# A change to a kernel

A Trainium2 kernel in raw Bass. Each change is traced through the code before it is run; then its result is given, and at the end why.

## The inputs

The reference program's inputs, by name, type and shape:

~~~text
x: float32 [16, 64, 256]
ctx_2048: float32 [16, 64, 256]
mask_BxS2_bk0: bool [16, 64]
g_xattn: float32 [2]
g_ffn: float32 [2]
L0_xattn_w: float32 [256]
L0_xattn_u: float32 [256]
L0_ffn_w_gate_up: float32 [2048, 256]
L0_ffn_w_proj: float32 [256, 1024]
L1_ffn_weight: float32 [256, 256]
L1_ffn_weight_scale: float32 []
L1_ffn_bias: float32 [256]
~~~

## The kernel

This version passes the check below. Parts that the changes do not touch are left out, as marked.

~~~python
from contextlib import ExitStack
import concourse.bass as bass
from concourse import mybir
from concourse.alu_op_type import AluOpType as ALU
ACT = mybir.ActivationFunctionType
AX_X = mybir.AxisListType.X
F32 = mybir.dt.float32
BF16 = mybir.dt.bfloat16
FP16 = mybir.dt.float16
U16 = mybir.dt.uint16
U8 = mybir.dt.uint8
P = 128
LN_EPS = 1e-5
RMS_EPS = 2.0 ** -23
GROUP = 64
SCALE_MIN = 1e-8
WARM_UP = 32
WEIGHT_CAP = 2.0 ** 59
FP8_MAX = 448.0
FP8_SCALE_MIN = 1e-7
FP8_LEAST_NORMAL = 2.0 ** -6
FP8_MAGIC = 1.5 * 2.0 ** 20
MASKED = 1e30
def gated_blocks(nc, x, ctx_in, mask, g_xattn, g_ffn, w_decay, u_bonus, w_gate_up, w_proj,
                 w_lin, w_lin_scale, b_lin, out):
    B, T, C = x.shape
    H = w_proj.shape[1]
    NTOK = B * T
    TILES = NTOK // P
    CHUNKS = 2
    TPC = TILES // CHUNKS
    CT = TPC * P
    BPC = B // CHUNKS
    CH = C // P
    HT = H // P
    RG = 4
    PAIRS = 6
    PARTS = [(0, TPC, 2), (TPC, TPC // 2, 4), (TPC + TPC // 2, TPC // 2, 6)]
    GU_PAIRS = 4
    assert (C, T, H, CT) == (256, 64, 1024, 512)
    with ExitStack() as ctx:
        def sb(name, shape, dt=F32):
            return ctx.enter_context(nc.sbuf_tensor(name, shape, dt))
        def sem(name):
            return ctx.enter_context(nc.semaphore(name))
        ps = ctx.enter_context(nc.psum_tensor("ps", [P, 8, 512], F32))
# ... lines 47 to 53 left out
        wT = sb("wT", [P, PAIRS, 1024], BF16)
        wabs = sb("wabs", [P, PAIRS, 1024], BF16)
        wscale = sb("wscale", [P, PAIRS, 1024], BF16)
        wmask = sb("wmask", [P, 2, 1024], BF16)
        wsign = sb("wsign", [P, 2, 1024], BF16)
        ident = sb("ident", [P, P])
        group_ones = sb("group_ones", [P, P], BF16)
        group_pick = sb("group_pick", [P, 2], BF16)
        ones_col = sb("ones_col", [P, 1])
# ... lines 63 to 76 left out
        tg = sb("tg", [P, 4])
        dec = sb("dec", [P, CH, CT])
        GR = sb("GR", [P, 2, CHUNKS * CH, BPC, T])
        Gs, R = GR[:, 0, :, :, :], GR[:, 1, :, :, :]
        GV = sb("GV", [P, CHUNKS * CH, BPC, T])
        SV = sb("SV", [P, CHUNKS * CH, CT])
# ... lines 83 to 115 left out
        E = sb("E", [P, TILES, P])
        bias_bc = sb("bias_bc", [P, C])
        bias_g = sb("bias_g", [P, C])
# ... lines 119 to 129 left out
        ET = wp_raw[:, 0, :]
# ... lines 131 to 139 left out
        res = xs
# ... lines 141 to 175 left out
        res_ready = [sem(f"res_ready{i}") for i in range(4)]
# ... lines 177 to 179 left out
        xn_ready = [sem(f"xn_ready{i}") for i in range(4)]
# ... lines 181 to 185 left out
        wsum_ps = sem("wsum_ps")
        wsc_raw = sem("wsc_raw")
# ... lines 188 to 210 left out
        rinv_ready = sem("rinv_ready")
        proj_ps = sem("proj_ps")
        qT_ps = sem("qT_ps")
        qT_ready = sem("qT_ready")
        sc_ps = sem("sc_ps")
        sc_read = sem("sc_read")
        scs_ready = sem("scs_ready")
        E_ready = sem("E_ready")
        ET_ps = sem("ET_ps")
        ET_ready = sem("ET_ready")
        att_ps = sem("att_ps")
        xn3T_ps = sem("xn3T_ps")
        xn3T_ready = sem("xn3T_ready")
        amax_ready = sem("amax_ready")
        amax_done = sem("amax_done")
        wlT_ps = sem("wlT_ps")
        wl_f = sem("wl_f")
        wl_ready = sem("wl_ready")
        resb_ready = sem("resb_ready")
        xq_ready = [sem("xq_ready_dve"), sem("xq_ready_pool")]
        lin_ps = sem("lin_ps")
        fin_ready = sem("fin_ready")
        finv_ready = sem("finv_ready")
        xqb_ready = sem("xqb_ready")
        xqt_ready = sem("xqt_ready")
        out_done = sem("out_done")
        x_t = x.rearrange("b t c -> (b t) c").rearrange("(i p) c -> p i c", p=P)
        ctx_t = ctx_in.rearrange("b t c -> (b t) c").rearrange("(i p) c -> p i c", p=P)
        out_t = out.rearrange("b t c -> (b t) c").rearrange("(i p) c -> p i c", p=P)
        wgu_t = w_gate_up.rearrange("(g r p) c -> g p r c", g=RG, p=P)
        wp_t = w_proj.rearrange("(d p) h -> p d h", p=P)
        wlin_t = w_lin.rearrange("(o p) i -> p o i", p=P)
        mask_t = mask.rearrange("(i two) m -> two i m", two=2)
        ROW_GROUPS = [0, 2, 1, 3]
        POOL_PAIRS = (1, 3, 5)
        def act_scales(p):
            return p + 1 if p == 0 else p
        def by_half(a):
            return a.rearrange("p (c t) -> p c t", c=CH)
        def xqt_block(k):
            return by_half(xqt[:, k, :])
        def xqm_block(k):
            return by_half(xqm[:, k, :])
        def xq_block(k):
            return xq[:, :, 2 * k * P:2 * (k + 1) * P]
        block = ctx.enter_context(nc.Block())
        @block.sync
        def _(sp):
# ... lines 259 to 271 left out
            sp.dma_start(wlin_raw[:, :, :], wlin_t).then_inc(in_wlin, 16)
            sp.dma_start(bias_bc[:, :], b_lin.partition_broadcast(P)).then_inc(in_bias, 16)
            for s in range(2):
                sp.dma_start(mask_u8[64 * s:64 * s + 64, :, :], mask_t[s].partition_broadcast(64)).then_inc(in_mask, 16)
            for k in range(4):
                sp.wait_ge(fin_ready, k + 1)
                sp.dma_start(out_t[:, 2 * k:2 * k + 2, :], res[:, 2 * k:2 * k + 2, :]).then_inc(out_done, 16)
            sp.wait_ge(out_done, 64)
        @block.gpsimd
        def _(pool):
            own = [0]
            def link(ins):
                own[0] += 1
                ins.then_inc(own_p, 1)
                pool.wait_ge(own_p, own[0])
            pool.memset(ident[:, :], 0.0).then_inc(ident_0, 1)
            pool.wait_ge(ident_0, 1)
            pool.affine_select(out=ident[:, :], in_=ident[:, :], compare_op=ALU.not_equal, fill=1.0, base=0,
# ... lines 290 to 299 left out
            pool.memset(dec.rearrange("p c (b t) -> p c b t", t=T)[:, :, :, 0:1], 0.0).then_inc(dec_0, 1)
            def power_and_shift(first, n, count):
                tiles = slice(first, first + n)
                pool.wait_ge(mv_ready[1], count)
                link(pool.tensor_scalar(ve[:, 1, tiles], mv[:, 1, tiles, 1], LN_EPS, 1.0, ALU.add, ALU.mult))
                link(pool.tensor_tensor(rstd[:, 1, tiles], ve[:, 1, tiles], minus_half[:, 0:n], ALU.pow))
                link(pool.tensor_scalar(nmean[:, tiles], mv[:, 1, tiles, 0], -1.0, 0.0, ALU.mult, ALU.add))
                pool.tensor_tensor(shift[:, tiles], nmean[:, tiles], rstd[:, 1, tiles], ALU.mult).then_inc(rstd_ready[1], 1)
            def power(stage, first, n, count):
                tiles = slice(first, first + n)
                pool.wait_ge(mv_ready[stage], count)
                link(pool.tensor_scalar(ve[:, stage, tiles], mv[:, stage, tiles, 1], LN_EPS, 1.0, ALU.add, ALU.mult))
                pool.tensor_tensor(rstd[:, stage, tiles], ve[:, stage, tiles], minus_half[:, 0:n],
                                   ALU.pow).then_inc(rstd_ready[stage], 1)
            def quant_there_0(p):
                b = p % 2
                pool.wait_ge(wsc_ready, p + 1)
                pool.wait_ge(wsum_ps, p + 1)
                if p >= 2:
                    pool.wait_ge(wq_ready, p - 1)
                pool.tensor_tensor(wmask[:, b, :], wscale[:, p, :], wabs[:, p, :], ALU.subtract).then_inc(wdiff_ready, 1)
            def quant_there_1(p):
                b = p % 2
                pool.wait_ge(wmask_ready, POOL_PAIRS.index(p) + 1)
                link(pool.tensor_tensor(wmask[:, b, :], wabs[:, p, :], wmask[:, b, :], ALU.add))
                pool.tensor_tensor(wmask[:, b, :], wmask[:, b, :], wsign[:, b, :], ALU.mult).then_inc(wmag_ready[1], 1)
            def wkv_products(k):
                h, c = k // CH, k % CH
                v = ctxT[:, c, h * CT:(h + 1) * CT].rearrange("p (b t) -> p b t", t=T)
                pool.wait_ge(ctxT_ready, k + 1)
                pool.wait_ge(G_ready, k + 1)
                pool.tensor_tensor(GV[:, k, :, 1:T], Gs[:, k, :, 1:T], v[:, :, 0:T - 1], ALU.mult).then_inc(GV_ready, 1)
            def wkv_out(k):
                pool.wait_ge(Rv_ready, k + 1)
                pool.tensor_tensor(num[:, k, :, :], num[:, k, :, :], SV[:, k, :].rearrange("p (b t) -> p b t", t=T),
                                   ALU.add).then_inc(num_ready, 1)
                pool.wait_ge(num_ready, k + 1)
                pool.wait_ge(inv_ready, k + 1)
                pool.tensor_tensor(y[:, k, :], num[:, k, :, :].rearrange("p b t -> p (b t)"), den[:, k, :],
                                   ALU.mult).then_inc(y_ready, 1)
# ... lines 340 to 342 left out
            for c in range(CH):
                pool.tensor_scalar(dec[:, c, :], dec[:, c, :], decay[:, c:c + 1], 0.0, ALU.mult,
                                   ALU.add).then_inc(dec_ready, 1)
            power(0, TPC, TPC, 2)
            wkv_products(0)
            wkv_products(1)
            wkv_out(0)
            wkv_out(1)
            quant_there_0(1)
            power_and_shift(0, TPC, 1)
            wkv_products(2)
            quant_there_1(1)
            wkv_products(3)
            pool.wait_ge(gmax_ready, 1)
            pool.partition_all_reduce(gmax_all[:, :], gmax[:, :], P, bass.bass_isa.ReduceOp.max).then_inc(gmax_done, 1)
            quant_there_0(3)
            quant_there_1(3)
            pool.wait_ge(in_mask, 32)
            link(pool.tensor_scalar(mask_f[:, :, :], mask_u8[:, :, :], 1.0, 0.0, ALU.mult, ALU.add))
            pool.memset(E[:, :, :], 0.0)
            pool.tensor_scalar(mask_add[:, :, :], mask_f[:, :, :], -1.0, MASKED, ALU.add, ALU.mult).then_inc(const_ready, 1)
            pool.wait_ge(in_bias, 16)
            pool.wait_ge(tg_ready, 1)
            link(pool.tensor_scalar(bias_g[:, :], bias_bc[:, :], tg[:, 3:4], 0.0, ALU.mult, ALU.add))
            def weight_part(n):
                if n == 0:
                    pool.wait_ge(wl_f, 1)
                    ins = pool.tensor_scalar(wl_parts[:, 0, :, :], wl[:, :, :], 1.0, 0.0, ALU.mult, ALU.add)
                elif n == 1:
                    ins = pool.tensor_tensor(wl_res[:, 0, :, :], wl[:, :, :], wl_parts[:, 0, :, :], ALU.subtract)
                elif n == 2:
                    ins = pool.tensor_scalar(wl_parts[:, 1, :, :], wl_res[:, 0, :, :], 1.0, 0.0, ALU.mult, ALU.add)
                else:
                    ins = pool.tensor_tensor(wl_parts[:, 2, :, :], wl_res[:, 0, :, :], wl_parts[:, 1, :, :], ALU.subtract)
                ins.then_inc(wl_ready, 1)
            def sum_squares(h):
                for j in range(HT):
                    pool.wait_ge(sq_ready, h * HT + j + 1)
                    if j == 0:
                        pool.tensor_scalar(sqsum[:, h, :], squares[0], 1.0, 0.0, ALU.mult, ALU.add).then_inc(sqsum_ready, 1)
                    else:
                        pool.wait_ge(sqsum_ready, h * HT + j)
                        pool.tensor_tensor(sqsum[:, h, :], sqsum[:, h, :], squares[j % 4], ALU.add).then_inc(sqsum_ready, 1)
                    if h == 0 and j == 1:
                        wkv_out(2)
                    if h == 0 and j == 2:
                        wkv_out(3)
                        quant_there_0(5)
                    if h == 0 and j == 4:
                        quant_there_1(5)
                    if h == 0 and j == 3:
                        power_and_shift(TPC, TPC, 2)
                    if h == 0 and j >= 4:
                        if j > 4:
                            pool.wait_ge(wl_ready, j - 4)
                        weight_part(j - 4)
                    if h == 1 and j == 1:
                        rms_power(0)
                    if h == 1 and j == 2:
                        power(2, 0, TPC, 1)
            def rms_power(h):
                pool.wait_ge(msq_ready, h + 1)
                pool.tensor_tensor(rinv[:, h, :], msq[:, h, :], minus_half[:, :], ALU.pow).then_inc(rinv_ready, 1)
            def add_bias(q):
                first, n, _ = PARTS[q]
                pool.wait_ge(xn_ready[3], q + 1)
                for i in range(first, first + n):
                    ins = pool.tensor_tensor(res[:, i, :], res[:, i, :], bias_g[:, :], ALU.add)
                ins.then_inc(resb_ready, 1)
            def part_power(stage, q):
                power(stage, PARTS[q][0], PARTS[q][1], q + 1)
            sum_squares(0)
            sum_squares(1)
            rms_power(1)
            part_power(2, 1)
            part_power(2, 2)
            part_power(3, 0)
            add_bias(0)
            part_power(3, 1)
            add_bias(1)
            part_power(3, 2)
            pool.wait_ge(amax_ready, 1)
            pool.partition_all_reduce(amax_all[:, :], amax1[:, :], P, bass.bass_isa.ReduceOp.max).then_inc(amax_done, 1)
            add_bias(2)
            pool.wait_ge(xqt_ready, 2)
            pool.tensor_tensor(xq_block(1), xqt_block(1), xqm_block(1), ALU.subtract).then_inc(xq_ready[1], 1)
        @block.scalar
        def _(act):
            act.dma_start(gates[:, 0:2], g_xattn.partition_broadcast(P)).then_inc(in_gates, 16)
            act.dma_start(gates[:, 2:4], g_ffn.partition_broadcast(P)).then_inc(in_gates, 16)
            act.dma_start(wls[:, :], w_lin_scale.partition_broadcast(P)).then_inc(in_wls, 16)
            act.wait_ge(in_gates, 32)
            act.activation(tg[:, :], gates[:, :], ACT.Tanh).then_inc(tg_ready, 1)
            act.preload_act_table_set("natural_log_exp_and_others")
            act.wait_ge(cols_ready, 1)
            act.activation(decay[:, :], decay_in[:, :], ACT.Exp).then_inc(decay_exp, 1)
            def front_values(h):
                for c in range(CH):
                    act.wait_ge(vT_ready, CH * h + c + 1)
                    act.activation(ctxT[:, c, h * CT:(h + 1) * CT], ps[:, 2 + c, :], ACT.Copy).then_inc(ctxT_ready, 1)
            def front_keys(h):
                if h == 0:
# ... lines 445 to 451 left out
            def invert(k):
                act.wait_ge(den_ready, k + 1)
                act.activation(den[:, k, :], den[:, k, :], ACT.Ln).then_inc(ln_den, 1)
                act.wait_ge(ln_den, k + 1)
                act.activation(den[:, k, :], den[:, k, :], ACT.Exp, scale=-1.0).then_inc(inv_ready, 1)
            def ln_apply(first, n, count):
                act.wait_ge(rstd_ready[1], count)
                for i in range(first, first + n):
                    ins = act.activation(xn[:, i, :], res[:, i, :], ACT.Identity, scale=rstd[:, 1, i:i + 1],
                                         bias=shift[:, i:i + 1])
                ins.then_inc(xn_ready[1], 1)
            def weights_in(p):
                act.wait_ge(wT_ps, p + 1)
                act.activation(wT[:, p, :], ps[:, 4:6, :].rearrange("p a b -> p (a b)"), ACT.Copy).then_inc(wT_ready, 1)
            def scales_in(p):
                act.wait_ge(wsum_ps, p + 1)
                act.activation(wscale[:, p, :], ps[:, 6:8, :].rearrange("p a b -> p (a b)"), ACT.Copy,
                               scale=1.0 / GROUP).then_inc(wsc_raw, 1)
            def xn_high(h):
                for c in range(CH):
                    act.wait_ge(xnT_ps, CH * h + c + 1)
                    act.activation(xhi[:, h, c, :], ps[:, 2 + c, :], ACT.Copy).then_inc(xhi_ready, 1)
# ... lines 474 to 495 left out
            def ffn_front(n):
                b = n % 2
                act.wait_ge(gate_ps, n + 1)
                if n >= 2:
                    act.wait_ge(h_ready, n - 1)
                act.activation(sil[:, b, :], ps[:, 4 + 2 * b, :], ACT.Silu).then_inc(sil_ready, 1)
            def ffn_back(n):
                h, j, b = n // HT, n % HT, n % 2
                act.wait_ge(h_ready, n + 1)
                act.activation(hhi[:, h, j, :], hbuf[:, b, :], ACT.Copy).then_inc(hhi_ready, 1)
                if n >= 4:
                    act.wait_ge(sqsum_ready, n - 3)
                act.activation(squares[n % 4], hbuf[:, b, :], ACT.Square).then_inc(sq_ready, 1)
            def columns(q):
                first, n, bank = PARTS[q]
                return slice(first * P, (first + n) * P), n * P, bank
            def q_in(q):
                cols, n, bank = columns(q)
                for c in range(CH):
                    act.wait_ge(qT_ps, CH * q + c + 1)
                    act.activation(qT[:, c, cols], ps[:, bank + c, 0:n], ACT.Copy).then_inc(qT_ready, 1)
            for n in range(CHUNKS * HT):
                ffn_front(n)
# ... lines 519 to 527 left out
            def softmax_exp(q):
                first, n, _ = PARTS[q]
                act.wait_ge(scs_ready, q + 1)
                for s in range(2):
                    r = slice(64 * s, 64 * s + 64)
                    act.activation(E[r, first:first + n, 64 * s:64 * s + 64], scs[r, first:first + n, :],
                                   ACT.Exp).then_inc(E_ready, 1)
            def attn_in(q):
                cols, n, bank = columns(q)
                act.wait_ge(ET_ps, q + 1)
                act.activation(ET[:, cols], ps[:, bank + 1, 0:n], ACT.Copy).then_inc(ET_ready, 1)
            def xn3_in(q):
                cols, n, bank = columns(q)
                for c in range(CH):
                    act.wait_ge(xn3T_ps, CH * q + c + 1)
                    act.activation(xn3T[:, c, cols], ps[:, bank + c, 0:n], ACT.Copy).then_inc(xn3T_ready, 1)
            softmax_exp(0)
            attn_in(0)
            q_in(1)
            q_in(2)
            softmax_exp(1)
            softmax_exp(2)
            xn3_in(0)
            attn_in(1)
            attn_in(2)
            xn3_in(1)
            xn3_in(2)
            act.wait_ge(xn3T_ready, len(PARTS) * CH)
            act.wait_ge(finv_ready, 1)
            for k in range(4):
                act.activation(by_half(xqe[:, k, :]), xn3T[:, :, 2 * k * P:2 * (k + 1) * P], ACT.Copy,
                               scale=finv[:, 0:1]).then_inc(xqb_ready, 1)
            for k in range(4):
                act.wait_ge(lin_ps, k + 1)
                act.activation(res[:, 2 * k:2 * k + 2, :].rearrange("p i c -> p (i c)"), ps[:, k, :], ACT.Copy).then_inc(fin_ready, 1)
        @block.tensor
        def _(pe):
            def front_values(h):
                pe.wait_ge(in_ctx[h], 16)
                for c in range(CH):
                    if h > 0:
                        pe.wait_ge(ctxT_ready, CH * (h - 1) + c + 1)
                    for i in range(TPC):
                        t = pe.transpose(ps[:, 2 + c, i * P:(i + 1) * P],
                                         ctx_sb[:, h * TPC + i, c * P:(c + 1) * P], ident[:, :])
                    t.then_inc(vT_ready, 1)
            def front_keys(h):
                pe.wait_ge(xn_ready[0], h + 1)
                if h == 0:
                    pe.wait_ge(guard_rows, 5)
                    pe.wait_ge(const_ready, 1)
                for c in range(CH):
                    if h > 0:
                        pe.wait_ge(R_ready, CH * (h - 1) + c + 1)
                    for i in range(TPC):
                        pe.matmul(ps[:, c, i * P:(i + 1) * P], xn[:, h * TPC + i, c * P:(c + 1) * P], ident[:, :],
                                  start=(i == 0), stop=False, skip_group_check=True)
                    for part in range(3):
                        mm = pe.matmul(ps[:, c, :], ngparts[0:1, part, c * P:(c + 1) * P], t_row[0:1, :],
                                       start=False, stop=(part == 2), skip_group_check=True)
                    mm.then_inc(kT_ready, 1)
            def weight_transposes(p):
# ... lines 590 to 615 left out
            def scale_picks():
                pe.wait_ge(wsc_ready, GU_PAIRS)
                pe.wait_ge(wT_ready, PAIRS)
                for p in range(GU_PAIRS):
                    for q in range(8):
                        n = 2 * (8 * (2 * (p % 2) + p // 2) + q)
                        mm = pe.matmul(ps[:, 5, n:n + 2], wscale[:, p, q * P:(q + 1) * P], group_pick[:, :],
                                       start=True, stop=True)
                mm.then_inc(gmax_ps, 1)
            def y_back(h):
                bank = 2
                pe.wait_ge(y_ready, CH * (h + 1))
                if h == 0:
                    pe.wait_ge(ctxT_ready, CHUNKS * CH)
                else:
                    pe.wait_ge(wl_f, 1)
                for i in range(TPC):
                    for c in range(CH):
                        o = (i % 2) * C + c * P
                        t = pe.transpose(ps[:, bank + i // 2, o:o + P], y[:, CH * h + c, i * P:(i + 1) * P], ident[:, :])
                    if i % 2:
                        t.then_inc(yT_ready, 1)
            def channel_major(stage, count, first, n, bank, ready):
                pe.wait_ge(xn_ready[stage], count)
                for c in range(CH):
                    for i in range(n):
                        t = pe.transpose(ps[:, bank + c, i * P:(i + 1) * P], xn[:, first + i, c * P:(c + 1) * P],
                                         ident[:, :])
                    t.then_inc(ready, 1)
            def gate_up(n):
                h, j, b = n // HT, n % HT, n % 2
                pe.wait_ge(wq_ready, 2 if j < 4 else 4)
                if n == 0:
                    pe.wait_ge(gmax_ready, 1)
                if n < 2 or n == HT or n == HT + 1:
                    pe.wait_ge(xlo_ready, CH * (h + 1))
                for up in range(2):
                    if n >= 2:
                        if up:
                            pe.wait_ge(h_ready, n - 1)
                        else:
                            pe.wait_ge(sil_ready, n - 1)
                    p = 2 * (j // 4) + up
                    jj = j % 4
                    for c in range(CH):
                        w = wT[:, p, c * 512 + jj * P:c * 512 + (jj + 1) * P]
                        pe.matmul(ps[:, 4 + 2 * b + up, :], w, xhi[:, h, c, :], start=(c == 0), stop=False)
                        mm = pe.matmul(ps[:, 4 + 2 * b + up, :], w, xlo[:, h, c, :], start=False, stop=(c == CH - 1))
                    mm.then_inc(up_ps if up else gate_ps, 1)
            def project(h, j):
                if h == 0 and j == 0:
                    pe.wait_ge(R_ready, CHUNKS * CH)
                    pe.wait_ge(wq_ready, PAIRS - 1)
                if h > 0 and j == 0:
                    pe.wait_ge(res_ready[2], 1)
                if h == 0 and j == HT // 2:
                    pe.wait_ge(wq_ready, PAIRS)
                pe.wait_ge(hlo_ready, h * HT + j + 1)
                wp = wT[:, GU_PAIRS + j // 4, (j % 4) * C:(j % 4 + 1) * C]
                for i in range(TPC):
                    o = (i % 2) * C
                    for part, first in ((hhi, True), (hlo, False)):
                        mm = pe.matmul(ps[:, i // 2, o:o + C], part[:, h, j, i * P:(i + 1) * P], wp,
                                       start=(first and j == 0 and i % 2 == 0), stop=(not first and j == HT - 1),
                                       skip_group_check=True)
                if j == HT - 1:
                    mm.then_inc(proj_ps, 1)
            def square_sums(h):
                bank = (2, 4)[h]
                pe.wait_ge(sqsum_ready, HT * (h + 1))
                for i in range(TPC):
                    mm = pe.matmul(ps[:, bank, i:i + 1], sqsum[:, h, i * P:(i + 1) * P], ones_col[:, :],
                                   start=True, stop=True)
                mm.then_inc(msq_ps, 1)
            def scores(q):
                first, n, bank = PARTS[q]
                pe.wait_ge(qT_ready, CH * (q + 1))
                for i in range(n):
                    for s in range(2):
                        r = (first + i) * P + 64 * s
                        for c in range(CH):
                            mm = pe.matmul(ps[64 * s:64 * s + 64, bank, i * T:(i + 1) * T],
                                           qT[:, c, r:r + 64], ctxT[:, c, r:r + 64],
                                           start=(c == 0), stop=(c == CH - 1))
                mm.then_inc(sc_ps, 1)
            def probs_back(q):
                first, n, bank = PARTS[q]
                pe.wait_ge(E_ready, 2 * (q + 1))
                for i in range(n):
                    t = pe.transpose(ps[:, bank + 1, i * P:(i + 1) * P], E[:, first + i, :], ident[:, :])
                t.then_inc(ET_ps, 1)
            def attend(q):
                first, n, bank = PARTS[q]
                pe.wait_ge(sc_read, q + 1)
                pe.wait_ge(ET_ready, q + 1)
                for i in range(n):
                    o = (i % 2) * C
                    mm = pe.matmul(ps[:, bank + i // 2, o:o + C], ET[:, (first + i) * P:(first + i + 1) * P],
                                   ctx_sb[:, first + i, :], start=True, stop=True)
                mm.then_inc(att_ps, 1)
            def linear_weight():
                pe.wait_ge(in_wlin, 16)
                for c in range(CH):
                    for o in range(2):
                        t = pe.transpose(ps[:, 3, c * C + o * P:c * C + (o + 1) * P],
                                         wlin_raw[:, o, c * P:(c + 1) * P], ident[:, :])
                t.then_inc(wlT_ps, 1)
            def residual_back(k, count):
                pe.wait_ge(resb_ready, count)
                for i in range(2):
                    pe.matmul(ps[:, k, i * C:(i + 1) * C], ident[:, :], res[:, 2 * k + i, :],
                              start=(i == 0), stop=False, skip_group_check=True)
            pe.wait_ge(ident_ready, 1)
            for _ in range(WARM_UP):
                pe.transpose(ps[:, 7, 0:P], ident[:, :], ident[:, :])
            front_values(0)
            weight_transposes(0)
            front_keys(0)
            pe.wait_ge(group_ready, 1)
            weight_transposes(1)
            weight_sums(0)
            front_values(1)
            front_keys(1)
            weight_transposes(2)
            weight_sums(1)
            weight_transposes(3)
            y_back(0)
            weight_sums(2)
            weight_transposes(4)
            weight_sums(3)
            weight_transposes(5)
            weight_sums(4)
            weight_sums(5)
            scale_picks()
            pe.wait_ge(res_ready[1], 1)
            channel_major(1, 1, 0, TPC, 2, xnT_ps)
            gate_up(0)
            linear_weight()
            for n in range(1, 5):
                gate_up(n)
            gate_up(5)
            project(0, 0)
            y_back(1)
            project(0, 1)
            project(0, 2)
            gate_up(6)
            project(0, 3)
            gate_up(7)
            pe.wait_ge(res_ready[1], 2)
            channel_major(1, 2, TPC, TPC, 2, xnT_ps)
            project(0, 4)
            project(0, 5)
            gate_up(HT)
            project(0, 6)
            gate_up(HT + 1)
            project(0, 7)
            square_sums(0)
            gate_up(HT + 2)
            gate_up(HT + 3)
            gate_up(HT + 4)
            project(1, 0)
            project(1, 1)
            gate_up(HT + 5)
            channel_major(2, 1, *PARTS[0], qT_ps)
            project(1, 2)
            project(1, 3)
            gate_up(HT + 6)
            scores(0)
            project(1, 4)
            gate_up(HT + 7)
            project(1, 5)
            project(1, 6)
            probs_back(0)
            project(1, 7)
            square_sums(1)
            attend(0)
            pe.wait_ge(msq_ready, 2)
            pe.wait_ge(h_ready, 2 * HT)
            channel_major(2, 2, *PARTS[1], qT_ps)
            channel_major(2, 3, *PARTS[2], qT_ps)
            scores(1)
            scores(2)
            pe.wait_ge(res_ready[3], 1)
            channel_major(3, 1, *PARTS[0], xn3T_ps)
            probs_back(1)
            attend(1)
            probs_back(2)
            attend(2)
            pe.wait_ge(res_ready[2], len(PARTS))
            residual_back(0, 1)
            residual_back(1, 1)
            pe.wait_ge(res_ready[3], 2)
            channel_major(3, 2, *PARTS[1], xn3T_ps)
            pe.wait_ge(xn3T_ready, CH)
            residual_back(2, 2)
            pe.wait_ge(res_ready[3], 3)
            channel_major(3, 3, *PARTS[2], xn3T_ps)
            residual_back(3, 3)
            pe.wait_ge(wl_ready, 4)
            for k in range(4):
                pe.wait_ge(xq_ready[k == 1], 1 if k < 2 else k)
                for i in range(2):
                    n = 2 * k + i
                    for c in range(CH):
                        for part in range(3):
                            mm = pe.matmul(ps[:, k, i * C:(i + 1) * C], xq[:, c, n * P:(n + 1) * P],
                                           wl_parts[:, part, c, :], start=False, stop=(c == CH - 1 and part == 2),
                                           skip_group_check=True)
                mm.then_inc(lin_ps, 1)
        @block.vector
        def _(dve):
            own = [0]
            def step(ins):
                own[0] += 1
                ins.then_inc(own_v, 1)
                return own[0]
            def after(count):
                dve.wait_ge(own_v, count)
            flat = "p b t -> p (b t)"
            def ln_stats(stage, first, n):
                last = None
                for i in range(first, first + n):
                    now = step(dve.bn_stats(stats[:, i, :], res[:, i, :]))
                    if i > first:
                        after(last)
                        step(dve.bn_aggr(mv[:, stage, i - 1, :], stats[:, i - 1, :]))
                    last = now
                after(last)
                dve.bn_aggr(mv[:, stage, first + n - 1, :], stats[:, first + n - 1, :]).then_inc(mv_ready[stage], 1)
            def ln_apply(stage, first, n, count):
                dve.wait_ge(mv_ready[stage], count)
                dve.wait_ge(rstd_ready[stage], count)
                for i in range(first, first + n):
                    ins = dve.tensor_scalar(xn[:, i, :], res[:, i, :], mv[:, stage, i, 0:1], rstd[:, stage, i:i + 1],
                                            ALU.subtract, ALU.mult)
                ins.then_inc(xn_ready[stage], 1)
            def wkv_weights(k):
                c = k % CH
                dve.wait_ge(G_ready, k + 1)
                if k < CH:
                    dve.wait_ge(dec_ready, c + 1)
                return step(dve.tensor_tensor_scan(S1[:, k, :], dec[:, c, :], Gs[:, k, :, :].rearrange(flat), 0.0,
                                                   ALU.mult, ALU.add))
            def wkv_denominator(k, s1):
                after(s1)
                dve.wait_ge(R_ready, k + 1)
                dve.scalar_tensor_tensor(out=den[:, k, :], in0=R[:, k, :, :].rearrange(flat), scalar=WEIGHT_CAP,
                                         in1=S1[:, k, :], op0=ALU.min, op1=ALU.add).then_inc(den_ready, 1)
            def wkv_values(k):
                h, c = k // CH, k % CH
                dve.wait_ge(ctxT_ready, k + 1)
                dve.wait_ge(GV_ready, k + 1)
                sv = step(dve.tensor_tensor_scan(SV[:, k, :], dec[:, c, :], GV[:, k, :, :].rearrange(flat), 0.0,
                                                 ALU.mult, ALU.add))
                after(sv)
                dve.scalar_tensor_tensor(out=num[:, k, :, :].rearrange(flat), in0=R[:, k, :, :].rearrange(flat),
                                         scalar=WEIGHT_CAP, in1=ctxT[:, c, h * CT:(h + 1) * CT], op0=ALU.min,
                                         op1=ALU.mult).then_inc(Rv_ready, 1)
            def wkv(k):
                wkv_denominator(k, wkv_weights(k))
                wkv_values(k)
            def residual(stage, first, n, bank, coef, count):
                for i in range(n):
                    o = (i % 2) * C
                    ins = dve.scalar_tensor_tensor(out=res[:, first + i, :], in0=ps[:, bank + i // 2, o:o + C],
                                                   scalar=coef(first + i), in1=res[:, first + i, :],
                                                   op0=ALU.mult, op1=ALU.add)
                ins.then_inc(res_ready[stage], 1)
                dve.wait_ge(res_ready[stage], count)
            def mix_out(h):
                dve.wait_ge(tg_ready, 1)
                dve.wait_ge(yT_ready, 2 * h + 2)
                residual(1, h * TPC, TPC, 2, lambda i: tg[:, 0:1], h + 1)
            def weights_abs(p):
                dve.wait_ge(wT_ready, p + 1)
                dve.tensor_scalar(wabs[:, p, :].bitcast(U16), wT[:, p, :].bitcast(U16), 0x7FFF, None,
                                  ALU.bitwise_and).then_inc(wabs_ready, 1)
            def weights_clip(p):
                dve.wait_ge(wsc_raw, act_scales(p))
                dve.tensor_scalar(wscale[:, p, :], wscale[:, p, :], SCALE_MIN, None, ALU.max).then_inc(wsc_ready, 1)
            def weights_scale(p):
                dve.wait_ge(wsum_ps, p + 1)
                dve.tensor_scalar(wscale[:, p, :], ps[:, 6:8, :].rearrange("p a b -> p (a b)"), 1.0 / GROUP, SCALE_MIN,
                                  ALU.mult, ALU.max).then_inc(wsc_ready, 1)
            def quant_sign(p):
                b = p % 2
                dve.wait_ge(wmag_ready[p in POOL_PAIRS], sum((q in POOL_PAIRS) == (p in POOL_PAIRS) for q in range(p + 1)))
                dve.tensor_scalar(wsign[:, b, :].bitcast(U16), wT[:, p, :].bitcast(U16), 0x8000, None,
                                  ALU.bitwise_and).then_inc(wsign_ready, 1)
                dve.wait_ge(wsign_ready, p + 1)
                dve.tensor_tensor(wT[:, p, :].bitcast(U16), wmask[:, b, :].bitcast(U16), wsign[:, b, :].bitcast(U16),
                                  ALU.bitwise_or).then_inc(wq_ready, 1)
            def quant_mask(p):
                b = p % 2
                dve.wait_ge(wdiff_ready, POOL_PAIRS.index(p) + 1)
                dve.tensor_tensor(wsign[:, b, :], wmask[:, b, :], wabs[:, p, :], ALU.is_lt).then_inc(wmask_ready, 1)
            def quant_here(p):
                b = p % 2
                dve.wait_ge(wsc_ready, p + 1)
                dve.wait_ge(wsum_ps, p + 1)
                if p >= 2:
                    dve.wait_ge(wq_ready, p - 1)
                after(step(dve.tensor_tensor(wmask[:, b, :], wscale[:, p, :], wabs[:, p, :], ALU.subtract)))
                n = step(dve.tensor_tensor(wsign[:, b, :], wmask[:, b, :], wabs[:, p, :], ALU.is_lt))
                after(n)
                after(step(dve.tensor_tensor(wmask[:, b, :], wabs[:, p, :], wmask[:, b, :], ALU.add)))
                dve.tensor_tensor(wmask[:, b, :], wmask[:, b, :], wsign[:, b, :], ALU.mult).then_inc(wmag_ready[0], 1)
            def xn_low(h):
                for c in range(CH):
                    dve.wait_ge(xhi_ready, CH * h + c + 1)
                    dve.tensor_tensor(xlo[:, h, c, :], ps[:, 2 + c, :], xhi[:, h, c, :], ALU.subtract).then_inc(xlo_ready, 1)
# ... lines 927 to 935 left out
            def ffn_low(n):
                h, j, b = n // HT, n % HT, n % 2
                dve.wait_ge(hhi_ready, n + 1)
                dve.tensor_tensor(hlo[:, h, j, :], hbuf[:, b, :], hhi[:, h, j, :], ALU.subtract).then_inc(hlo_ready, 1)
            def mean_square(h):
                dve.wait_ge(msq_ps, h + 1)
                dve.tensor_scalar(msq[:, h, :], ps[:, (2, 4)[h], 0:TPC], 1.0 / H, rms_eps[:, 0:1], ALU.mult,
                                  ALU.add).then_inc(msq_ready, 1)
            def ffn_coef(h):
                dve.wait_ge(rinv_ready, h + 1)
                after(step(dve.tensor_scalar(rcoef[:, h, :], rinv[:, h, :], tg[:, 2:3], None, ALU.mult)))
            def ffn_out(q):
                first, n, _ = PARTS[q]
                dve.wait_ge(proj_ps, 1 + (q > 0))
                residual(2, first, n, (first % TPC) // 2, lambda i: rcoef[:, i // TPC, i % TPC:i % TPC + 1], q + 1)
            def softmax_in(q):
                first, n, bank = PARTS[q]
                tiles = slice(first, first + n)
                dve.wait_ge(sc_ps, q + 1)
                dve.scalar_tensor_tensor(out=sc[:, tiles, :].rearrange("p i m -> p (i m)"), in0=ps[:, bank, 0:n * T],
                                         scalar=float(C) ** -0.5,
                                         in1=mask_add[:, tiles, :].rearrange("p i m -> p (i m)"),
                                         op0=ALU.mult, op1=ALU.add).then_inc(sc_read, 1)
                dve.wait_ge(sc_read, q + 1)
                after(step(dve.tensor_reduce(smax[:, tiles], sc[:, tiles, :], AX_X, ALU.max)))
                dve.tensor_tensor(scs[:, tiles, :], sc[:, tiles, :], smax[:, tiles].unsqueeze(2).broadcast_to([P, n, T]),
                                  ALU.subtract).then_inc(scs_ready, 1)
            def softmax_out(q):
                tiles = slice(PARTS[q][0], PARTS[q][0] + PARTS[q][1])
                dve.wait_ge(E_ready, 2 * (q + 1))
                after(step(dve.tensor_reduce(ssum[:, tiles], E[:, tiles, :], AX_X, ALU.add)))
                after(step(dve.reciprocal(sinv[:, tiles], ssum[:, tiles])))
                after(step(dve.scalar_tensor_tensor(out=scoef[:, tiles], in0=sinv[:, tiles], scalar=tg[:, 1:2],
                                                    in1=valid[:, tiles], op0=ALU.mult, op1=ALU.mult)))
            def attn_out(q):
                first, n, bank = PARTS[q]
                dve.wait_ge(att_ps, q + 1)
                residual(3, first, n, bank, lambda i: scoef[:, i:i + 1], q + 1)
            def part_stats(stage, q):
                ln_stats(stage, PARTS[q][0], PARTS[q][1])
            def part_apply(stage, q):
                ln_apply(stage, PARTS[q][0], PARTS[q][1], q + 1)
            def greatest(q):
                first, n, _ = PARTS[q]
                dve.wait_ge(xn_ready[3], q + 1)
                return step(dve.tensor_reduce(amax[:, q:q + 1], xn[:, first:first + n, :].rearrange("p i c -> p (i c)"),
                                              AX_X, ALU.max, apply_absolute_value=True))
# ... lines 983 to 989 left out
            def gate_up_bound():
                dve.wait_ge(gmax_ps, 1)
                dve.tensor_reduce(gmax[:, :], ps[:, 5, 0:64].rearrange("p (g n) -> p g n", g=2), AX_X,
                                  ALU.max).then_inc(gmax_ready, 1)
# ... lines 994 to 1001 left out
            def linear_weight():
                dve.wait_ge(wlT_ps, 1)
                dve.wait_ge(in_wls, 16)
                dve.tensor_scalar(wl[:, :, :].rearrange("p c o -> p (c o)"), ps[:, 3, :], wls[:, 0:1], tg[:, 3:4],
                                  ALU.mult, ALU.mult).then_inc(wl_f, 1)
# ... lines 1007 to 1015 left out
            after(n1)
            dve.tensor_tensor(bonus[:, :], ucol[:, :], guard[:, :], ALU.add)
            dve.wait_ge(guard_rows, 2)
            dve.tensor_tensor(ngres[:, :], ngrow[:, :], ngparts[:, 0, :], ALU.subtract).then_inc(guard_rows, 1)
# ... lines 1020 to 1032 left out
            weights_scale(1)
            quant_here(0)
            weights_abs(3)
            mix_out(0)
            ln_stats(1, 0, TPC)
            weights_clip(2)
            weights_abs(4)
            quant_mask(1)
            weights_clip(3)
            wkv_denominator(2, wkv_weights(2))
            weights_abs(5)
            weights_clip(4)
            quant_sign(0)
            weights_clip(5)
            gate_up_bound()
            wkv_denominator(3, wkv_weights(3))
            quant_sign(1)
            xn_low(0)
            power_of_two()
            quant_mask(3)
            for n in range(CHUNKS * HT):
                ffn_mul(n)
                if n >= 1:
                    ffn_low(n - 1)
                if n == 0:
                    quant_here(2)
                if n == 1:
                    quant_sign(2)
                    linear_weight()
                    wkv_values(2)
                if n == 2:
                    quant_sign(3)
                    wkv_values(3)
                if n == 3:
                    quant_here(4)
                    quant_sign(4)
                if n == 4:
                    mix_out(1)
                    ln_stats(1, TPC, TPC)
                if n == 5:
                    quant_mask(5)
                if n == 7:
                    xn_low(1)
                    quant_sign(5)
                if n == HT:
                    dve.wait_ge(const_ready, 2)
                    dve.tensor_reduce(valid[:, :], mask_f[:, :, :], AX_X, ALU.max)
                if n == HT + 2:
                    mean_square(0)
                if n == HT + 3:
                    ffn_coef(0)
                    ffn_out(0)
                    part_stats(2, 0)
                if n == HT + 4:
                    part_apply(2, 0)
                if n == HT + 6:
                    softmax_in(0)
            ffn_low(CHUNKS * HT - 1)
            mean_square(1)
            softmax_out(0)
            ffn_coef(1)
            ffn_out(1)
            part_stats(2, 1)
            ffn_out(2)
            part_stats(2, 2)
            part_apply(2, 1)
            part_apply(2, 2)
            attn_out(0)
            part_stats(3, 0)
            softmax_in(1)
            softmax_in(2)
            part_apply(3, 0)
            greatest(0)
            softmax_out(1)
            softmax_out(2)
            attn_out(1)
            part_stats(3, 1)
            attn_out(2)
            part_stats(3, 2)
            part_apply(3, 1)
            greatest(1)
            part_apply(3, 2)
            after(greatest(2))
            dve.tensor_reduce(amax1[:, :], amax[:, :], AX_X, ALU.max).then_inc(amax_ready, 1)
            dve.wait_ge(amax_done, 1)
            after(step(dve.tensor_scalar(fscale[:, :], amax_all[:, :], 1.0 / FP8_MAX, FP8_SCALE_MIN, ALU.mult, ALU.max)))
            dve.reciprocal(finv[:, :], fscale[:, :]).then_inc(finv_ready, 1)
            dve.wait_ge(finv_ready, 1)
            dve.wait_ge(xn3T_ready, len(PARTS) * CH)
            def exponent(k):
                dve.wait_ge(xqb_ready, k + 1)
                return step(dve.tensor_scalar(xqe[:, k, :].bitcast(U16), xqe[:, k, :].bitcast(U16), 0x7F80, None,
                                              ALU.bitwise_and))
            def rounder(k, e):
                after(e)
                return step(dve.tensor_scalar(xqm[:, k, :], xqe[:, k, :], FP8_LEAST_NORMAL, FP8_MAGIC, ALU.max, ALU.mult))
            m = rounder(0, exponent(0))
            for k in range(4):
                e = exponent(k + 1) if k < 3 else None
                after(m)
                dve.scalar_tensor_tensor(out=xqt_block(k), in0=xn3T[:, :, 2 * k * P:2 * (k + 1) * P],
                                         scalar=finv[:, 0:1], in1=xqm_block(k), op0=ALU.mult,
                                         op1=ALU.add).then_inc(xqt_ready, 1)
                if k < 3:
                    m = rounder(k + 1, e)
# ... lines 1138 to 1140 left out
_INS = ['x', 'ctx_2048', 'mask_BxS2_bk0', 'g_xattn', 'g_ffn', 'L0_xattn_w', 'L0_xattn_u', 'L0_ffn_w_gate_up',
        'L0_ffn_w_proj', 'L1_ffn_weight', 'L1_ffn_weight_scale', 'L1_ffn_bias']
_OUTS = [((16, 64, 256), 'float32')]
def kernel(**inputs):
# ... lines 1145 to 1147 left out
    from concourse.bass_utils import run_bass_kernel_spmd as _run
    nc = _bacc.Bacc("TRN2", target_bir_lowering=False, num_devices=1)
    arrays, args = {}, []
    for name in _INS:
# ... lines 1152 to 1155 left out
        args.append(nc.dram_tensor(f"in_{name}_dram", a.shape, _mybir.dt.from_np(a.dtype), kind="ExternalInput").ap())
    for i, (shape, dtype) in enumerate(_OUTS):
        dt = _mybir.dt.from_np(_np.dtype(dtype))
        args.append(nc.dram_tensor(f"out_{i}_dram", shape, dt, kind="ExternalOutput").ap())
# ... lines 1160 to 1164 left out
~~~

## The check

Each version is built for the chip and then run in the instruction-level simulator with its race detector on. The run must end, and the outputs must be finite and agree with the reference within bounds. A version can fail by a data race, a semaphore race, a deadlock, NaN or inf, wrong values, a read of memory that it has not written, or a refusal by the build. The simulator fills memory that was never written with NaN and refuses most reads of bytes that still belong to an earlier tile. The race detector takes semaphore waits and drains, with what follows from them, as order. Queue order serves between TensorE's matmuls and transposes, except in the row-tile case below; on another engine it does not order a compute instruction's write after an earlier compute instruction's read, whatever the distance. It also counts as data races, when nothing orders them, two engines on one PSUM bank and 32-partition quadrant, reads included; two matmuls from different row tiles of one tiling mode into one bank and quadrant; and two Pool instructions in which different Q7 cores both read or both write the same 16 partitions, the cores being counted from each operand's start partition. A wait on an engine's compute instruction covers its earlier compute instructions. Most reads of SBUF or PSUM bytes last written under another tensor's name are refused, padding included.

## Change 1, to the kernel above

~~~diff
--- before.py
+++ after.py
@@ -15,6 +15,8 @@
 GROUP = 64
 SCALE_MIN = 1e-8
 WARM_UP = 32
+WARM_FFN = 8
+WARM_TAIL = 12
 WEIGHT_CAP = 2.0 ** 59
 FP8_MAX = 448.0
 FP8_SCALE_MIN = 1e-7
@@ -226,7 +228,7 @@
         wlT_ps = sem("wlT_ps")
         wl_f = sem("wl_f")
         wl_ready = sem("wl_ready")
-        resb_ready = sem("resb_ready")
+        bias_ready = sem("bias_ready")
         xq_ready = [sem("xq_ready_dve"), sem("xq_ready_pool")]
         lin_ps = sem("lin_ps")
         fin_ready = sem("fin_ready")
@@ -363,7 +365,7 @@
             pool.tensor_scalar(mask_add[:, :, :], mask_f[:, :, :], -1.0, MASKED, ALU.add, ALU.mult).then_inc(const_ready, 1)
             pool.wait_ge(in_bias, 16)
             pool.wait_ge(tg_ready, 1)
-            link(pool.tensor_scalar(bias_g[:, :], bias_bc[:, :], tg[:, 3:4], 0.0, ALU.mult, ALU.add))
+            pool.tensor_scalar(bias_g[:, :], bias_bc[:, :], tg[:, 3:4], 0.0, ALU.mult, ALU.add).then_inc(bias_ready, 1)
             def weight_part(n):
                 if n == 0:
                     pool.wait_ge(wl_f, 1)
@@ -388,9 +390,8 @@
                     if h == 0 and j == 2:
                         wkv_out(3)
                         quant_there_0(5)
-                    if h == 0 and j == 4:
+                    if h == 0 and j == 3:
                         quant_there_1(5)
-                    if h == 0 and j == 3:
                         power_and_shift(TPC, TPC, 2)
                     if h == 0 and j >= 4:
                         if j > 4:
@@ -403,12 +404,6 @@
             def rms_power(h):
                 pool.wait_ge(msq_ready, h + 1)
                 pool.tensor_tensor(rinv[:, h, :], msq[:, h, :], minus_half[:, :], ALU.pow).then_inc(rinv_ready, 1)
-            def add_bias(q):
-                first, n, _ = PARTS[q]
-                pool.wait_ge(xn_ready[3], q + 1)
-                for i in range(first, first + n):
-                    ins = pool.tensor_tensor(res[:, i, :], res[:, i, :], bias_g[:, :], ALU.add)
-                ins.then_inc(resb_ready, 1)
             def part_power(stage, q):
                 power(stage, PARTS[q][0], PARTS[q][1], q + 1)
             sum_squares(0)
@@ -417,13 +412,10 @@
             part_power(2, 1)
             part_power(2, 2)
             part_power(3, 0)
-            add_bias(0)
             part_power(3, 1)
-            add_bias(1)
             part_power(3, 2)
             pool.wait_ge(amax_ready, 1)
             pool.partition_all_reduce(amax_all[:, :], amax1[:, :], P, bass.bass_isa.ReduceOp.max).then_inc(amax_done, 1)
-            add_bias(2)
             pool.wait_ge(xqt_ready, 2)
             pool.tensor_tensor(xq_block(1), xqt_block(1), xqm_block(1), ALU.subtract).then_inc(xq_ready[1], 1)
         @block.scalar
@@ -547,9 +539,9 @@
             q_in(2)
             softmax_exp(1)
             softmax_exp(2)
-            xn3_in(0)
             attn_in(1)
             attn_in(2)
+            xn3_in(0)
             xn3_in(1)
             xn3_in(2)
             act.wait_ge(xn3T_ready, len(PARTS) * CH)
@@ -720,11 +712,16 @@
                         t = pe.transpose(ps[:, 3, c * C + o * P:c * C + (o + 1) * P],
                                          wlin_raw[:, o, c * P:(c + 1) * P], ident[:, :])
                 t.then_inc(wlT_ps, 1)
-            def residual_back(k, count):
-                pe.wait_ge(resb_ready, count)
+            def residual_back(k):
                 for i in range(2):
-                    pe.matmul(ps[:, k, i * C:(i + 1) * C], ident[:, :], res[:, 2 * k + i, :],
-                              start=(i == 0), stop=False, skip_group_check=True)
+                    pe.matmul(ps[:, k, i * C:(i + 1) * C], ident[:, :], bias_g[:, :], start=(i == 0), stop=False,
+                              skip_group_check=True)
+                for i in range(2):
+                    pe.matmul(ps[:, k, i * C:(i + 1) * C], ident[:, :], res[:, 2 * k + i, :], start=False, stop=False,
+                              skip_group_check=True)
+            def keep_warm(n, bank):
+                for _ in range(n):
+                    pe.matmul(ps[:, bank, :], group_ones[:, :], wabs[:, 0, 0:512], start=True, stop=True)
             pe.wait_ge(ident_ready, 1)
             for _ in range(WARM_UP):
                 pe.transpose(ps[:, 7, 0:P], ident[:, :], ident[:, :])
@@ -749,24 +746,25 @@
             scale_picks()
             pe.wait_ge(res_ready[1], 1)
             channel_major(1, 1, 0, TPC, 2, xnT_ps)
+            keep_warm(WARM_FFN, 4)
             gate_up(0)
             linear_weight()
             for n in range(1, 5):
                 gate_up(n)
+            y_back(1)
             gate_up(5)
             project(0, 0)
-            y_back(1)
             project(0, 1)
+            gate_up(6)
             project(0, 2)
-            gate_up(6)
             project(0, 3)
+            pe.wait_ge(res_ready[1], 2)
             gate_up(7)
-            pe.wait_ge(res_ready[1], 2)
             channel_major(1, 2, TPC, TPC, 2, xnT_ps)
             project(0, 4)
             project(0, 5)
+            project(0, 6)
             gate_up(HT)
-            project(0, 6)
             gate_up(HT + 1)
             project(0, 7)
             square_sums(0)
@@ -785,32 +783,34 @@
             gate_up(HT + 7)
             project(1, 5)
             project(1, 6)
-            probs_back(0)
             project(1, 7)
             square_sums(1)
+            probs_back(0)
             attend(0)
             pe.wait_ge(msq_ready, 2)
             pe.wait_ge(h_ready, 2 * HT)
+            keep_warm(WARM_TAIL, 5)
             channel_major(2, 2, *PARTS[1], qT_ps)
             channel_major(2, 3, *PARTS[2], qT_ps)
             scores(1)
             scores(2)
+            pe.wait_ge(bias_ready, 1)
+            pe.wait_ge(res_ready[2], len(PARTS))
             pe.wait_ge(res_ready[3], 1)
-            channel_major(3, 1, *PARTS[0], xn3T_ps)
+            residual_back(0)
             probs_back(1)
             attend(1)
             probs_back(2)
             attend(2)
-            pe.wait_ge(res_ready[2], len(PARTS))
-            residual_back(0, 1)
-            residual_back(1, 1)
+            channel_major(3, 1, *PARTS[0], xn3T_ps)
+            residual_back(1)
             pe.wait_ge(res_ready[3], 2)
             channel_major(3, 2, *PARTS[1], xn3T_ps)
             pe.wait_ge(xn3T_ready, CH)
-            residual_back(2, 2)
+            residual_back(2)
             pe.wait_ge(res_ready[3], 3)
+            residual_back(3)
             channel_major(3, 3, *PARTS[2], xn3T_ps)
-            residual_back(3, 3)
             pe.wait_ge(wl_ready, 4)
             for k in range(4):
                 pe.wait_ge(xq_ready[k == 1], 1 if k < 2 else k)
@@ -1058,22 +1058,22 @@
                     quant_here(2)
                 if n == 1:
                     quant_sign(2)
+                    quant_sign(3)
                     linear_weight()
                     wkv_values(2)
                 if n == 2:
-                    quant_sign(3)
                     wkv_values(3)
+                    quant_here(4)
                 if n == 3:
-                    quant_here(4)
                     quant_sign(4)
                 if n == 4:
+                    quant_mask(5)
                     mix_out(1)
                     ln_stats(1, TPC, TPC)
-                if n == 5:
-                    quant_mask(5)
+                if n == 6:
+                    quant_sign(5)
                 if n == 7:
                     xn_low(1)
-                    quant_sign(5)
                 if n == HT:
                     dve.wait_ge(const_ready, 2)
                     dve.tensor_reduce(valid[:, :], mask_f[:, :, :], AX_X, ALU.max)
@@ -1102,9 +1102,9 @@
             softmax_in(1)
             softmax_in(2)
             part_apply(3, 0)
-            greatest(0)
             softmax_out(1)
             softmax_out(2)
+            greatest(0)
             attn_out(1)
             part_stats(3, 1)
             attn_out(2)
~~~

### Trace

1. Hunks in order.
 - Constants `WARM_FFN = 8` and `WARM_TAIL = 12`; semaphore `resb_ready` becomes `bias_ready`.
 - Pool: `bias_g` increments `bias_ready` instead of using `link`; `quant_there_1(5)` moves from j=4 to j=3, before `power_and_shift(TPC, TPC, 2)`; `add_bias` and its three calls go.
 - ACT: `xn3_in(0)` moves behind `attn_in(1)` and `attn_in(2)`.
 - PE: `residual_back` adds `bias_g` by matmul; `keep_warm` writes bank 4, later bank 5. `y_back(1)`, `gate_up(6)`, the `res_ready[1]` wait, `project(0, 6)`, `probs_back(0)` and the tail are reordered.
 - DVE: `quant_sign(3)`, `quant_here(4)`, `quant_mask(5)`, `quant_sign(5)` and `greatest(0)` move.

2. Does losing `link` expose `bias_g`? Its only remaining reader is PE, behind `pe.wait_ge(bias_ready, 1)`. The inputs keep their waits `in_bias` 16 and `tg_ready` 1. The operand is fp32 [128, 256], legal as a moving operand against fp32 `ident`. Each row of `bias_g` holds the same bias, so `ident.T @ bias_g` gives every token its bias.

3. Does any Pool instruction need a wait that left with `add_bias`? `part_power(3, q)` waits on `mv_ready[3]` and writes its own tiles. The all-reduce waits on `amax_ready`. The last subtract waits `xqt_ready` 2, which follows `amax_done` through DVE. No printed Pool access borrowed the removed `xn_ready[3]` wait.

4. Accumulation in `residual_back(0)`, bank 0: bias into columns 0:256 with start, bias into 256:512 without, then res tiles 0 and 1 without. The Trainium skill's PSUM page says a first_mm clears the whole bank's bits on the written quadrants, and a matmul without it overwrites where the bit is clear and adds where it is set. Trip 1 sets bias on the left, trip 2 overwrites on the right, trips 3 and 4 add. The linear matmuls use `start=False`. Later starts before them: banks 4/5/6/7 from probs_back, attend and channel_major, and banks 2/3 from `channel_major(3, 1)`, which comes before `residual_back(2)` and `(3)`. No partial sum is cleared.

5. Are banks 0 to 3 free when `residual_back` writes? Banks 0 and 1 held `project(1, ·)`, read by `ffn_out(1)` (bank 0) and `ffn_out(2)` (bank 1); `res_ready[2] >= 3` now stands before `residual_back(0)`. Banks 2 and 3 hold xn3T of part 0; `xn3T_ready >= CH` stands before `residual_back(2)` and hence `(3)`. Closed.

6. Are the res tiles final? k=0,1 read tiles 0 to 3, written last by `attn_out(0)`: `res_ready[3] >= 1`. k=2 reads 4,5 under `>= 2`; k=3 reads 6,7 under `>= 3`. LayerNorm reads of res precede `xn_ready[3]`, and ACT overwrites res only after `lin_ps`, which follows both. Without `add_bias` res is simply the pre-bias value, and the sum is the same up to rounding.

7. Tail cycle? PE: `residual_back(0)` needs `attn_out(0)`, which needs only `attend(0)`, earlier. `probs_back(1)` needs E 4, from `softmax_exp(1)`, from DVE `softmax_in(1)`, from `scores(1)`, earlier. `attend(1)` needs `attn_in(1)`, now ahead of `xn3_in(0)` on ACT, which would otherwise wait for `channel_major(3, 1)` behind `attend(2)`. The two moves match. DVE `softmax_out(1)` needs only E 4; `greatest(0)` needs `part_apply(3, 0)`, already issued. `channel_major(3, 2)` uses banks 4,5 after `res_ready[3] >= 2` and ET evacuation. No cycle.

8. `keep_warm(8, 4)`: weight_transposes' banks 4,5 are evacuated, as `scale_picks` waits `wT_ready` 6. Operands: bf16 [128,128] and [128,512], one bank out. `wabs[:, 0]` comes from `weights_abs(0)`; `wsc_ready` 4 seen by PE includes pair 0's scale, whose sum follows wabs (weight_sums' own lines are out). `keep_warm(12, 5)`: bank 5 was last read by `ffn_mul(14)`; `h_ready >= 16` precedes it. `square_sums(1)` is in bank 4, `msq_ready` 2 waited. `channel_major(2, 2)` then overwrites columns 0:256; the leftovers are not read. Whether a view of `wabs` is reused is in left-out lines.

9. Quantisation order. Signs still run 0 to 5, so `wsign_ready` and `wq_ready` counts hold. `quant_sign(3)` at n=1 needs `wmag_ready[1]` 2, from Pool's `quant_there_1(3)`, whose mask is made before the loop. `quant_here(4)` at n=2 needs wq 3, given at n=1. `quant_mask(5)` at n=4 needs wdiff 3, from Pool j=2, which waits wq 4 (n=1) and `sq_ready` 3; that same wq 4 orders its write of `wsign[:, 1]` after pair 3's read. Pool j=3 then needs `wmask_ready` 3, issued before `mix_out(1)`, so `power_and_shift` still finds `mv_ready[1]` 2. `quant_sign(5)` at n=6 needs Pool j=3. No backward edge.

10. `y_back(1)` before `gate_up(5)`: it needs `wl_f` (n=1) and y 4, from Pool j=2, needing Rv 4 (n=2), `sq_ready` 3 and `inv_ready` 4. `gate_up(4)` needs wq 4 from n=1. Banks 2,3: xlo 2 and wl_f cover the readers. The place of `invert(3)` on ACT is left out; it would have to precede `ffn_front(5)`.

11. `project(0, 6)` before `gate_up(8)`: hlo 7 is made by `ffn_low(6)` in DVE trip 7, after `ffn_mul(7)`, whose gate_up is earlier. It needs ACT `ffn_back(6)` before `ffn_front(8)`; ACT's loop body is left out, but a one-trip lag, like DVE's, satisfies it. The earlier `res_ready[1]` wait before `gate_up(7)` depends on DVE trip 4 only.

12. `probs_back(0)` after `square_sums(1)`: bank 3, with qT evacuated through `scores(0)`'s wait. DVE's `mean_square(1)` still precedes `softmax_out(0)`, and neither waits for the other.

13. No fault is found in printed lines. The riskiest new access is `residual_back(0)` into bank 0, closed by `pe.wait_ge(res_ready[2], len(PARTS))`. What remains is the ACT loop's hidden order, where a hang would arise. Forecast: the run ends with correct values.

Verdict before the run: it passes the check (chance of passing: 81 in 100).

### Result

The version passed the check.

## Why change 1 passed

A near version failed with a data race:

~~~text
PsumBankConflict: PSUM bank conflict (core 0): PE WRITE(ps) and the earlier Activation READ(ps) both use PSUM bank 6, partitions 0-31, and nothing orders them: the earlier instruction is Activation instruction #36 and engine PE is only synchronized with Activation instructions through #35.
Prior Instruction I-337 : ACT Activation wait:S[wsum_ps]>=6 out=[dt.bfloat16@wscale_set+5120:[[6144, 128], [1, 1024]]] in=[dt.float32@ps_set+3072:[[4096, 128], [1, 1024]], 0, 0.015625, 0] func=ActivationFunctionType.Copy  update:S[wsc_raw]++1
[cut]
~~~

From that version to this one:

~~~diff
--- before.py
+++ after.py
@@ -747,5 +747,5 @@
             pe.wait_ge(res_ready[1], 1)
             channel_major(1, 1, 0, TPC, 2, xnT_ps)
-            keep_warm(WARM_FFN, 6)
+            keep_warm(WARM_FFN, 4)
             gate_up(0)
             linear_weight()
~~~

The easiest place to break was the first new dummy matmul, `keep_warm(WARM_FFN, 4)`, which stands before `gate_up(0)`. It must have every other engine's use of its bank ordered before it.

For bank 4 that use is ACT's `weights_in(p)`, reading `ps[:, 4:6, :]`. `scale_picks` closes it with `pe.wait_ge(wT_ready, PAIRS)`, all six evacuations.

The near version wrote bank 6. ACT reads banks 6 and 7 in `scales_in(p)`. The message's prior instruction waits `S[wsum_ps]>=6` and updates `wsc_raw`, so it is pair 5's read. PE was synchronized only through Activation #35; that read is #36. `pe.wait_ge(wsc_ready, GU_PAIRS)` covers only four scales. The first waits that cover it, `pe.wait_ge(wq_ready, 2 if j < 4 else 4)` and `pe.wait_ge(gmax_ready, 1)`, come inside `gate_up(0)`, behind `keep_warm`: DVE posts both counts after `weights_clip(5)`. The same waits protect the later writes to banks 6 and 7 by `gate_up(1)`.

The deciding rule, from the check and the message, counts two engines on one PSUM bank and quadrant, unordered, as a race. The skill's PSUM page says the chip also raises an error when two engines access one bank and quadrant at the same time; the near version on a chip is not run.

The trace in hindsight. Step 8 decided it: bank 4 is closed by `wT_ready` 6.

Step 7 is false in "needs only `attend(0)`": `attn_out(0)` also uses `scoef` from `softmax_out(0)`, and sits in DVE's queue behind `ffn_out(2)` and `part_apply(2, 2)`. No cycle results.

In step 9 the write of `wsign[:, 1]` is that of `quant_mask(5)`; `quant_there_0(5)` writes `wmask[:, 1]`, which `quant_sign(3)` read before raising `wq_ready` to 4, so the same count orders both.

Steps 8, 10 and 11 rested partly on left-out lines: weight_sums, the reuse of `wabs`, the place of `invert(3)`, and ACT's loop body. The simulator pass settles these doubts for the checker; a chip is not run.

To carry over. When a dummy matmul is placed ahead of the stage whose waits freed the PSUM banks, check for the bank it writes that the last read by another engine is covered by a wait already issued on PE, since neighbouring banks may be freed by different semaphores.
